# A change to a kernel

A Trainium2 kernel in Tile. Each change is traced through the code before it is run; then its result is given, and at the end why.

## The kernel

This version passes the check below. Parts that the changes do not touch are left out, as marked.

~~~python
from collections import deque
from contextlib import ExitStack, contextmanager
import concourse.bass as bass
import concourse.tile as tile
from concourse import mybir
from concourse.bass import ds
from concourse._compat import with_exitstack
from concourse.masks import make_identity
F32 = mybir.dt.float32
BF16 = mybir.dt.bfloat16
F16 = mybir.dt.float16
I32 = mybir.dt.int32
AF = mybir.ActivationFunctionType
OP = mybir.AluOpType
AX = mybir.AxisListType
ENG = mybir.EngineType
P = 128
EPS = 1e-5
class _Kernel:
    def __init__(self, ctx, tc, a, out):
        self.ctx, self.tc, self.nc, self.a, self.out = ctx, tc, tc.nc, a, out
        self.N, self.D = a["x"].shape
# ... lines 23 to 45 left out
        self.main = ctx.enter_context(tc.tile_pool(name="main", bufs=1))
        self.work = ctx.enter_context(tc.tile_pool(name="work", bufs=2))
        self.dram = ctx.enter_context(
            tc.tile_pool(name="dram", bufs=1, space=bass.MemoryType.DRAM)
        )
    @contextmanager
    def banks(self, **tags):
        with self.tc.tile_pool(name="psum", bufs=1, space=bass.MemoryType.PSUM) as pool:
            self.psum, self.tags = pool, tags
            yield
    def ps(self, tag, name, shape=(P, 512), dt=F32):
        return self.psum.tile(list(shape), dt, tag=tag, name=name, bufs=self.tags[tag])
    def ps_a(self, name):
        return self.ps("A", name, (P, 1024))
    def ps_b(self, name):
        return self.ps("B", name)
    def row_bcast(self, dst, src, n, offset=0):
        ap = bass.AP(tensor=src.tensor, offset=src.offset + offset, ap=[[0, P], [1, n]])
        self.nc.sync.dma_start(dst, ap)
    def load_values(self, row, engine, most):
        loads, values = self.nc.values_load_multi_w_load_instructions(
            row, engines=[engine], min_val=0, max_val=most,
            skip_runtime_bounds_check_because="the row is clamped", bass_reorder=False,
        )
        for ins in loads:
            self.tc.keep_in_program_order(ins)
        return values
    def constants(self):
        nc, c = self.nc, self.main
        self.ident = c.tile([P, P], F32, name="ident")
        make_identity(nc, self.ident)
        self.ones = c.tile([P, P], F32, name="ones")
        nc.vector.memset(self.ones, 1.0)
        self.before = c.tile([P, P], F32, name="before")
# ... lines 80 to 83 left out
        self.eps = c.tile([P, 1], F32, name="eps")
        nc.vector.memset(self.eps, EPS)
        assert self.EC <= 512 and self.MT <= 512 and self.half <= 2048
        nums = self.tc.tile_pool(name="nums", bufs=1)
        with nums as pool:
            iota_i = pool.tile([P, 512], I32, name="iota_i")
            nc.gpsimd.iota(iota_i, pattern=[[1, 512]], base=0, channel_multiplier=0)
            self.iota = c.tile([P, 512], F32, name="iota")
            nc.vector.tensor_copy(self.iota, iota_i)
        part_i = self.work.tile([P, 1], I32, name="part_i", bufs=1)
        nc.gpsimd.iota(part_i, pattern=[[1, 1]], base=0, channel_multiplier=1)
        self.pcols = c.tile([P, 3], F32, name="pcols")
# ... lines 96 to 98 left out
        self.norow = c.tile([P, 1], F32, name="norow")
# ... lines 100 to 103 left out
    def load_x(self):
        nc, NT = self.nc, self.NT
        self.x = self.main.tile([P, NT, self.D], F32, name="x")
        full = self.N // P
        nc.gpsimd.memset(self.x[:, NT - 1, :], 0.0)
        xr = self.a["x"][0 : full * P, :].rearrange("(t p) d -> p t d", p=P)
        for t in range(0, full, 6):
            e = min(full, t + 6)
            nc.sync.dma_start(self.x[:, t:e, :], xr[:, t:e, :])
        if full < NT:
            nc.sync.dma_start(self.x[: self.N - full * P, NT - 1, :], self.a["x"][full * P :, :])
    def layer_norm(self, name):
        xn = self.normed(name)
        self.norm_tiles(xn, 0, self.NT)
        return xn
    def normed(self, name):
        return self.main.tile([P, self.NT, self.D], F32, tag="xn", name=name)
    def norm_tiles(self, xn, t0, t1):
        nc = self.nc
        mv = self.work.tile([P, self.NT, 2], F32, name="ln_mv", bufs=2)
        for t in range(t0, t1):
            st = self.work.tile([P, 6], F32, name="ln_st", bufs=4)
            nc.vector.bn_stats(st, self.x[:, t, :])
            nc.vector.bn_aggr(mv[:, t, :], st)
        rs = self.work.tile([P, self.NT], F32, name="ln_rs", bufs=2)
# ... lines 129 to 135 left out
    def norm_pieces(self, xn, t0, t1):
        nc = self.nc
        n = t1 - t0
        mv = self.work.tile([P, self.NT, 2], F32, name="ln_mv", bufs=2)
        for t in range(t0, t1):
            st = self.work.tile([P, 6], F32, name="ln_st", bufs=4)
# ... lines 142 to 145 left out
        rs = self.work.tile([P, self.NT], F32, name="ln_rs", bufs=2)
# ... lines 147 to 155 left out
    def transposed(self, src, n, name, evac=None, pool=None):
        nc, c = self.nc, n // P
        pt = self.ps_b(f"ps_{name}")
        for i in range(c):
            nc.tensor.transpose(pt[:, i * P : (i + 1) * P], src[:, i * P : (i + 1) * P], self.ident)
        dst = (pool or self.work).tile([P, c, P], F32, tag=f"T{c}", name=name, bufs=3)
        (evac or nc.scalar.copy)(dst.rearrange("p c q -> p (c q)"), pt[:, :n])
        return dst
    def ranked(self, pool, key, nb, cols, tiles, name):
        nc = self.nc
        cum = pool.tile([P, nb, cols], F32, name=f"{name}_cum")
        cnt = pool.tile([P, nb], F32, name=f"{name}_cnt")
# ... lines 168 to 176 left out
        n_i = pool.tile([P, nb], I32, name=f"{name}_ni")
        nc.vector.tensor_scalar(n_i, ps2[:, :nb], float(P - 1), None, op0=OP.add)
        nc.vector.tensor_scalar(n_i, n_i, 7, None, op0=OP.logical_shift_right)
        n_f = pool.tile([P, nb], F32, name=f"{name}_nf")
        nc.vector.tensor_copy(n_f, n_i)
        end = pool.tile([P, nb], F32, name=f"{name}_end")
# ... lines 183 to 185 left out
        base = pool.tile([P, nb], F32, name=f"{name}_base")
# ... lines 187 to 193 left out
        bk = pool.tile([1, tiles], F32, name=f"{name}_bk")
# ... lines 195 to 202 left out
        rows, rest = divmod(self.E, EC)
# ... lines 204 to 215 left out
    def sort_constants(self, c):
        nc, EC, NT = self.nc, self.EC, self.NT
        NS, C, NK = self.NS, self.SC, self.NK
        def row(name, pattern, n, dt, base=0, mult=0):
            i = rows.tile([P, n], I32, tag="row_i", name=f"{name}_i", bufs=1)
            nc.gpsimd.iota(i, pattern=pattern, base=base, channel_multiplier=mult)
            t = c.tile([P, n], dt, name=name)
            nc.vector.tensor_copy(t, i)
            return t
        J, KC = self.SJ, NK // self.CH
        with self.tc.tile_pool(name="rows", bufs=1) as rows:
# ... lines 227 to 231 left out
        self.room = c.tile([P, NT], F32, name="room")
# ... lines 233 to 236 left out
        def starts(name, n, step):
            t = c.tile([P, n], F32, name=name)
            nc.gpsimd.memset(t, 1.0)
            nc.gpsimd.memset(t.rearrange("p (a b) -> p a b", b=step)[:, :, 0:1], 0.0)
            return t
# ... lines 242 to 244 left out
        self.before_h = c.tile([P, P], BF16, name="before_h")
        nc.vector.tensor_copy(self.before_h, self.before)
        self.ones_h = c.tile([P, P], BF16, name="ones_h")
        nc.vector.memset(self.ones_h, 1.0)
        self.ident_h = self.main.tile([P, P], F16, name="ident_h")
        nc.vector.tensor_copy(self.ident_h, self.ident)
    def edge_table(self, name, V):
        nc, CH, n = self.nc, self.CH, self.MT + self.OT
        trash = self.NS * P * (self.NK // CH)
        tab = self.dram.tile([n * P // CH + trash, CH * V], F16, name=f"{name}_tab")
        with self.tc.tile_pool(name=f"{name}_init", bufs=1) as pool:
            z = pool.tile([P, P * V], F16, name=f"{name}_z")
            nc.gpsimd.memset(z, 0.0)
            rows = tab[: n * P // CH, :].rearrange("(k a) c -> k (a c)", a=P // CH)
            for k in range(0, n, P):
                m = min(P, n - k)
                nc.sync.dma_start(rows[k : k + m, :], z[:m, :])
        return tab
    def zero_sums(self, name, W):
        nc = self.nc
        sums = self.dram.tile([self.NT, P, W], F32, name=name)
        with self.tc.tile_pool(name=f"{name}_init", bufs=1) as pool:
            z = pool.tile([P, 5, W], F32, name=f"{name}_z")
            nc.gpsimd.memset(z, 0.0)
            for b in range(0, self.NT, 5):
                n = min(5, self.NT - b)
                nc.sync.dma_start(sums[b : b + n].rearrange("b p w -> p b w"), z[:, :n, :])
        return sums
    def sort_edges(self, pool, rp, name, seg, other, value, bits, tab, help, roomy):
        nc, tc, EC, NT, MT, OT = self.nc, self.tc, self.EC, self.NT, self.MT, self.OT
        NS, C, NK, CH, J = self.NS, self.SC, self.NK, self.CH, self.SJ
        KC, PT = NK // CH, P // CH
        assert CH == 8 and PT == 16
        V = tab.shape[1] // CH
        st = {}
        def tl(shape, dt, nm, at=rp, **kw):
            return at.tile(shape, dt, name=f"{name}_{nm}", **kw)
        def tmp(dt, nm="tmp"):
            return rp.tile([P, EC], dt, tag="row", name=f"{name}_{nm}", bufs=16 if roomy else 7)
# ... lines 284 to 334 left out
            def small(nm, k=n, dt=F32):
                return tl([P, k], dt, nm)
            def bs(t):
                return t.rearrange("p (b s) -> p b s", s=NS)
            def sb(t):
                return t.rearrange("p (s b) -> p s b", b=NT)
# ... lines 341 to 471 left out
        def move(s, mp):
            pp, kp, dig, to = st["pp"], st["kp"], st["dig"], st["to"]
            ps = self.ps_b(f"{name}_mv")
            for j0 in range(0, C, J):
# ... lines 476 to 487 left out
                nc.vector.tensor_tensor(
                    rec, hk[:, :, None, :].to_broadcast([P, NK, V, J]),
                    dig[:, None, :, t0 : t0 + J].to_broadcast([P, NK, V, J]), op=OP.mult,
                )
                for j in range(J):
# ... lines 493 to 509 left out
        def load():
            nb, m = self.KB, MT // self.KB
            st["idx"] = self.main.tile([P, MT], I32, tag="idx", name=f"{name}_idx")
            st["row"] = self.main.tile([P, MT], F32, tag="row", name=f"{name}_row")
            st["val"] = self.main.tile([P, MT], F32, tag="val", name=f"{name}_val")
            wide = [
                self.dram.tile([MT // 2, 2 * P + 8], BF16, name=f"{name}_w{i}")
                for i in range(1 + (not bits))
            ]
            with tc.tile_pool(name=f"{name}_back", bufs=1) as bp:
                tk = bp.tile([P, nb, P, V], F16, name=f"{name}_tk")
                rows = tab[: MT * PT, :].rearrange("(k a) (e v) -> k (a e) v", a=PT, v=V)
                for i in range(nb):
                    ld = nc.sync.dma_start(tk[:m, i], rows[i * m : (i + 1) * m])
                    for s in sent:
                        tc.add_manual_dep(
# ... lines 526 to 531 left out
                def turned(v):
                    pt = self.ps("B", f"{name}_pt", (P, 1024), F16)
                    for i in range(nb):
                        nc.tensor.transpose(
                            pt[:, i * P : i * P + m], tk[:m, i, :, v], self.ident_h[:m, :m]
                        )
                    return pt[:, : nb * P].rearrange("p (i k) -> p i k", k=P)[:, :, :m]
                def kept(t):
                    return t.rearrange("p (i k) -> p i k", k=m)
                nc.vector.tensor_scalar(
                    kept(st["idx"]), turned(0), float(self.half), None, op0=OP.add
                )
                nc.vector.tensor_scalar(kept(st["row"]), turned(1), -1.0, None, op0=OP.add)
                for i, w in enumerate(wide):
                    wb = bp.tile([P, nb, P + 8], BF16, name=f"{name}_wb{i}")
# ... lines 547 to 551 left out
                if bits:
                    d = [bp.tile([P, MT], I32, name=f"{name}_d{v}") for v in range(3)]
# ... lines 554 to 560 left out
        st["more"] = self.main.tile([1, 1], I32, tag="more", name=f"{name}_more")
        st["buckets"] = self.dram.tile([4 * P, 1], I32, name=f"{name}_buckets")
        st["tab"], st["V"] = tab, V
        def ranking():
            yield from load_in()
            yield from places()
        return ranking(), [lambda mp, s=s: move(s, mp) for s in range(NS)], load
    def join_bits(self, out, d):
        nc = self.nc
        nc.vector.scalar_tensor_tensor(
            d[0], d[1], 11, d[0], op0=OP.logical_shift_left, op1=OP.bitwise_or
        )
        nc.vector.scalar_tensor_tensor(
            out, d[2], 22, d[0], op0=OP.logical_shift_left, op1=OP.bitwise_or
        )
    def parts(self, dst, src, tmp):
        nc = self.nc
        nc.vector.tensor_copy(dst[0], src)
        nc.vector.tensor_sub(tmp, src, dst[0])
        nc.vector.tensor_copy(dst[1], tmp)
        nc.vector.tensor_sub(tmp, tmp, dst[1])
        nc.vector.tensor_copy(dst[2], tmp)
    def edges_beyond(self, name, st, table, width, near, W, message, sums):
        nc, tc, V, nv = self.nc, self.tc, st["V"], near.shape[2]
        PT = P // self.CH
        more = nc.values_load(
# ... lines 587 to 592 left out
        with tc.If(more > 0):
            with tc.tile_pool(name=f"{name}_far", bufs=1) as pool:
                def tl(nm, shape, dt=F32):
                    return pool.tile([P] + shape, dt, name=f"{name}_{nm}")
                acc = tl("acc", [self.NB, W])
                nc.vector.memset(acc, 0.0)
                with tc.For_i(0, more) as k:
                    rec = tl("rec", [V], F16)
                    nc.sync.dma_start(rec, recs[ds(k, 1)].rearrange("o p v -> p (o v)"))
                    bk = pool.tile([1, 1], I32, name=f"{name}_b")
                    nc.sync.dma_start(bk, st["buckets"][ds(k, 1), :])
                    b = self.load_values(bk[0:1, 0:1], ENG.DVE, self.NB - 1)[0]
                    idx, row, val = tl("i", [1], I32), tl("r", [1]), tl("v", [1])
                    nc.vector.tensor_scalar(idx, rec[:, 0:1], float(self.half), None, op0=OP.add)
                    nc.vector.tensor_scalar(row, rec[:, 1:2], -1.0, None, op0=OP.add)
                    if V == 5:
                        d = tl("d", [3], I32)
# ... lines 610 to 617 left out
                    )
                    oh = tl("oh", [P])
                    nc.vector.tensor_scalar(oh, self.iota[:, :P], row, None, op0=OP.is_equal)
                    pt = self.ps_b("ps_far")
                    nc.tensor.transpose(pt[:, :P], oh, self.ident)
                    oht = tl("oht", [P])
                    nc.vector.tensor_copy(oht, pt[:, :P])
                    mine = tl("mine", [1, nv])
                    nc.vector.tensor_copy(mine, near[:, ds(b, 1), :])
                    pn = self.ps_b("ps_far")
                    nc.tensor.matmul(pn[:, :nv], oht, mine[:, 0, :], start=True, stop=True)
                    msg = message(pool, rows, pn[:, :nv], val, oh)
                    pm = self.ps_b("ps_far")
                    nc.tensor.matmul(pm[:, :W], oh, msg, start=True, stop=True)
                    nc.vector.tensor_tensor(
                        acc[:, ds(b, 1), :], acc[:, ds(b, 1), :], pm[:, None, :W], op=OP.add
                    )
                nc.sync.dma_start(sums.rearrange("b p w -> p b w"), acc[:, : self.NT, :])
    def edge_groups(self):
        out = []
        for b, n in enumerate(self.tiles):
            for j in range(0, n, self.GRP):
                m = min(self.GRP, n - j)
                assert m % 2 == 0
                out.append((b, self.first[b] + j, m, j == 0, j + m == n))
        return out
    def edges(
        self, pool, st, table, width, into, near, others, messages, W, sums, finish,
        fill=(), prepare=None,
    ):
        nc, tc, G = self.nc, self.tc, self.GRP
        nv = near.shape[3]
        hold = self.ps("hold", "ps_hold")
        numbers = hold[:, :256]
        nc.vector.tensor_copy(numbers, self.iota[:, :256])
        self.numbers, self.weights_ps = numbers, hold[:, 256:]
        groups = self.edge_groups()
        wide, live, more, bank, closers = {}, {}, {}, {}, []
        self.queue = deque([fill] if fill else [])
        def piece(most):
            while self.queue and most > 0:
                cost = next(self.queue[0], None)
                if cost is None:
                    self.queue.popleft()
                else:
                    most -= cost
        def spread(g):
            b, k, n, head = groups[g][:4]
            wide[g] = []
            for i, w in enumerate(st["wide"]):
                t = pool.tile([P, G // 2, 2 * P + 8], BF16, name=f"wide{i}", bufs=3)
                src = w[k // 2 : (k + n) // 2, :].rearrange("(o k) r -> o (k r)", o=1)
                nc.sync.dma_start(
                    t[:, : n // 2, :].rearrange("p k r -> p (k r)"),
                    src.to_broadcast([P, n // 2 * (2 * P + 8)]),
                )
                wide[g].append(t[:, : n // 2, : 2 * P])
            if head:
                more[b] = pool.tile([P, W], F32, name="more")
                nc.sync.dma_start(more[b], sums[b])
        def gather(g):
            k, n = groups[g][1:3]
            rows = pool.tile([P, G, into], F32, name="rows", bufs=self.rows_bufs)
            for j in range(n):
                nc.gpsimd.indirect_dma_start(
                    out=rows[:, j, :width], out_offset=None, in_=table,
                    in_offset=bass.IndirectOffsetOnAxis(
                        ap=st["idx"][:, k + j : k + j + 1], axis=0
                    ),
                )
            return rows
        def hots(g):
            b, k, n = groups[g][:3]
            sh = [P, n, P]
            made = []
            for i, (at, _) in enumerate([(self.pcol1, None)] + others):
                t = pool.tile([P, G // 2, 2 * P], BF16, name=f"hot{i}", bufs=2)
                nc.vector.tensor_scalar(
                    t[:, : n // 2, :], wide[g][min(i, 1)], at, None, op0=OP.is_equal
                )
                made.append(t)
            del wide[g]
            oh = pool.tile([P, G, P], F32, name="oh", bufs=self.oh_bufs)
            nc.vector.tensor_tensor(
                oh[:, :n, :], numbers[:, None, :P].to_broadcast(sh),
                st["row"][:, k : k + n, None].to_broadcast(sh), op=OP.is_equal,
            )
            pe = self.ps("near", "ps_near")
            picks = [near[:, b]] + [v for _, v in others]
            for j in range(n):
                for i, (t, v) in enumerate(zip(made, picks)):
                    nc.tensor.matmul(
                        pe[:, j * 3 * nv : (j + 1) * 3 * nv],
                        t[:, j // 2, j % 2 * P : (j % 2 + 1) * P],
                        v.rearrange("p q v -> p (q v)"),
                        start=(i == 0), stop=(i == len(picks) - 1),
                    )
            return oh, pe
        def message(g):
            b, k, n, head, last = groups[g]
            rows, oh, pe = live.pop(g)
            own = pool.tile([P, G, nv], F32, name="near", bufs=3)
            nc.vector.tensor_reduce(
                own[:, :n, :],
                pe[:, : n * 3 * nv].rearrange("p (j q v) -> p j v q", q=3, v=nv), AX.X, OP.add,
            )
            oh, msg = messages(k, n, rows, own, oh)
            if head:
                bank[b] = self.ps("sums", "ps_sums")
            for j in range(n):
                nc.tensor.matmul(
                    bank[b][:, :W], oh[:, j, :], msg[:, j, :],
                    start=(head and j == 0), stop=(last and j == n - 1),
                )
        def close(b):
            acc = pool.tile([P, W], F32, name="acc")
            nc.vector.tensor_add(acc, bank.pop(b)[:, :W], more.pop(b))
            yield from finish(b, acc)
        def go_on():
            for c in list(closers):
                if next(c, self) is self:
                    closers.remove(c)
# ... lines 740 to 761 left out
    def heads_features(self):
        nc, a, NT, D = self.nc, self.a, self.NT, self.D
        H, _, O = a["L0_gnn_Ws"].shape
        self.H, self.O = H, O
        HO, C = H * O, D // P
# ... lines 767 to 769 left out
        aw = small.tile([P, H, awl], F32, name="aw")
        self.row_bcast(aw.rearrange("p h o -> p (h o)"), a["L0_gnn_aw"], H * awl)
        self.aw = aw
        self.ab = small.tile([P, H], F32, name="ab")
        self.row_bcast(self.ab, a["L0_gnn_ab"], H)
        self.table0 = self.dram.tile([self.NP, self.W0], F32, name="table0")
        self.near0 = self.main.tile([P, self.NB, H], F32, name="near0")
        nc.vector.memset(self.near0, 0.0)
        with self.tc.tile_pool(name="feat", bufs=2) as pool:
            w = pool.tile([P, C, HO + 2 * H], F32, name="w_feat", bufs=1)
            bias = pool.tile([P, HO + 2 * H], F32, name="b_feat", bufs=1)
            self.row_bcast(bias[:, :HO], a["L0_gnn_bs"], HO)
            for c in range(C):
                nc.sync.dma_start(
# ... lines 784 to 786 left out
            tmp = pool.tile([P, H, O], F32, name="w_tmp")
            for dst in [w[:, c, :] for c in range(C)] + [bias]:
                for i, lo in enumerate((O, 0)):
                    nc.vector.tensor_mul(
# ... lines 791 to 797 left out
            for t0 in range(0, NT, 5):
                f = pool.tile([P, 5, HO + 2 * H], F32, name="f0")
                n = min(5, NT - t0)
                for t in range(t0, t0 + n):
                    xt = self.transposed(xn[:, t, :], D, "x_t")
                    pf = self.ps_b("ps_f0")
                    for c in range(C):
# ... lines 805 to 807 left out
                        )
                    nc.vector.tensor_add(f[:, t - t0, :], pf[:, : HO + 2 * H], bias)
                nc.vector.tensor_copy(self.near0[:, t0 : t0 + n, :], f[:, :n, HO + H :])
                nc.sync.dma_start(t0v[:, t0 : t0 + n, :], f[:, :n, : self.W0])
    def heads_edges(self, st, fill, done):
        nc, NT, H, O, G, MT = self.nc, self.NT, self.H, self.O, self.GRP, self.MT
        HO, W = H * O, self.W0
        def own_part(own, val, ap):
            for h in range(H):
                nc.vector.tensor_scalar(
                    ap(own, h), val, self.aw[:, h, 2 * O : 2 * O + 1],
                    self.ab[:, h : h + 1], op0=OP.mult, op1=OP.add,
                )
        def far(pool, rows, near, val, oh):
            s = pool.tile([P, H], F32, name="far_s0")
            own_part(s, val, lambda t, h: t[:, h : h + 1])
            nc.vector.tensor_add(s, s, near)
            nc.vector.tensor_add(s, s, rows[:, HO:])
            nc.vector.tensor_scalar(s, s, -1.0 / 20.0, 0.0, op0=OP.mult, op1=OP.min)
            msg = pool.tile([P, W], F32, name="far_m0")
            nc.scalar.activation(msg[:, HO:], s, AF.Exp)
            nc.vector.tensor_tensor(
                msg[:, :HO].rearrange("p (h o) -> p h o", o=O),
                rows[:, :HO].rearrange("p (h o) -> p h o", o=O),
                msg[:, HO:, None].to_broadcast([P, H, O]), op=OP.mult,
            )
            return msg
        self.edges_beyond("s0", st, self.table0, W, self.near0, W, far, self.sums0)
        with self.tc.tile_pool(name="edge0", bufs=2) as pool:
            near = pool.tile([P, NT, 3, H], BF16, name="near0p", bufs=1)
            tmp = pool.tile([P, NT, H], F32, name="near0t", bufs=1)
            self.parts([near[:, :, q, :] for q in range(3)], self.near0[:, :NT, :], tmp)
            own = pool.tile([P, MT, H], F32, name="own", bufs=1)
            own_part(own, st["val"], lambda t, h: t[:, :, h])
            def messages(k, n, rows, near, oh):
                s = pool.tile([P, G, H], F32, name="s0")
                s = s[:, :n, :]
                nc.vector.tensor_add(s, near[:, :n, :], rows[:, :n, HO:])
                nc.vector.tensor_add(s, s, own[:, k : k + n, :])
                nc.vector.tensor_scalar(s, s, -1.0 / 20.0, 0.0, op0=OP.mult, op1=OP.min)
                msg = pool.tile([P, G, W], F32, name="msg0", bufs=3)
                w = self.weights_ps[:, : n * H].rearrange("p (j h) -> p j h", h=H)
                nc.scalar.activation(w, s, AF.Exp)
                nc.scalar.activation(msg[:, :n, HO:], s, AF.Exp)
                nc.vector.tensor_tensor(
                    msg[:, :n, :HO].rearrange("p j (h o) -> p j h o", o=O),
                    rows[:, :n, :HO].rearrange("p j (h o) -> p j h o", o=O),
                    w[:, :, :, None].to_broadcast([P, n, H, O]), op=OP.mult,
                )
                return oh, msg
            def finish(b, acc):
                if b == NT - 1:
                    nc.vector.tensor_scalar(acc[:, HO:], acc[:, HO:], self.norow, None, op0=OP.add)
                r = pool.tile([P, H], F32, name="r0")
                nc.vector.reciprocal(r, acc[:, HO:])
                v = acc[:, :HO].rearrange("p (h o) -> p h o", o=O)
                nc.vector.tensor_tensor(v, v, r[:, :, None].to_broadcast([P, H, O]), op=OP.mult)
                nc.vector.tensor_add(self.x[:, b, :], self.x[:, b, :], acc[:, :HO])
                self.queue.append(done(b))
                yield
            self.edges(
                pool, st, self.table0, W, W, near, [], messages, W, self.sums0, finish, fill
            )
    def gate(self, pool):
        nc, a, NT, D = self.nc, self.a, self.NT, self.D
        NE = a["L0_ffn_w1"].shape[0]
        C = D // P
        assert NT * NE <= 512
        self.xtab = self.dram.tile([self.NP, D], F32, name="xtab")
        xv = self.xtab.rearrange("(t p) d -> p t d", p=P)
        gw = pool.tile([P, C, NE], F32, name="gw")
        nc.sync.dma_start(gw, a["L0_ffn_gate_w"].rearrange("(c p) e -> p c e", p=P))
        self.gate_b = pool.tile([P, NE], F32, name="gb")
        self.row_bcast(self.gate_b, a["L0_ffn_gate_b"], NE)
        self.logits = pool.tile([P, NT, NE], F32, name="logits")
# ... lines 883 to 907 left out
    def experts(self, fill, done):
        nc, tc, a, NT, D = self.nc, self.tc, self.a, self.NT, self.D
        NE, _, HID = a["L0_ffn_w1"].shape
        C, HC = D // P, HID // P
        RT = (2 * self.NP + NE * (P - 1)) // P
        J = self.SJ
        with tc.tile_pool(name="moe", bufs=2) as pool:
            xtab, pr = self.xtab, self.logits
            ytab = self.dram.tile([P * RT, D], F32, name="ytab")
            sh = [P, NT, NE]
            def big(name):
                return pool.tile(sh, F32, name=name, bufs=1)
            def col(name, dt=F32):
                return pool.tile([P, NT], dt, name=name, bufs=1)
            def wide(v):
                return v[:, :, None].to_broadcast(sh)
            m = col("m")
            nc.vector.tensor_reduce(m, pr, AX.X, OP.max)
# ... lines 926 to 929 left out
            nc.vector.tensor_mul(pr, pr, wide(m))
            ie = self.iota[:, None, :NE].to_broadcast(sh)
            hot, top = [], []
            tmp = big("tmp")
            for i in range(2):
                v, ix, oh = col(f"top{i}"), col(f"ix{i}"), big(f"hot{i}")
                nc.vector.tensor_reduce(v, pr, AX.X, OP.max)
                nc.vector.tensor_tensor(tmp, pr, wide(v), op=OP.is_lt)
# ... lines 938 to 941 left out
                nc.vector.tensor_scalar(ix, ix, float(NE - 1), None, op0=OP.min)
                nc.vector.tensor_tensor(oh, ie, wide(ix), op=OP.is_equal)
                if i == 0:
                    nc.vector.scalar_tensor_tensor(
                        pr, oh, -2.0, pr, op0=OP.mult, op1=OP.add
                    )
                hot.append(oh)
                top.append(v)
            gs = col("gs")
# ... lines 951 to 958 left out
            NC = 2 * NT
            ni = pool.tile([P, RT * J], I32, name="num_ri", bufs=1)
            nc.gpsimd.iota(ni, pattern=[[1, RT], [0, J]], base=0, channel_multiplier=0)
            num_r = pool.tile([P, RT, J], F16, name="num_r", bufs=1)
            nc.vector.tensor_copy(num_r.rearrange("p r j -> p (r j)"), ni)
            ti = pool.tile([P, 2, NT], I32, name="tok_i", bufs=1)
            nc.gpsimd.iota(ti, pattern=[[0, 2], [P, NT]], base=0, channel_multiplier=1)
            tok = pool.tile([P, NC], F16, name="tok", bufs=1)
            nc.vector.tensor_scalar(
                tok, ti.rearrange("p i t -> p (i t)"), -float(self.half), None, op0=OP.add
            )
            lo = pool.tile([P, NC], F16, name="lo", bufs=1)
            hi = pool.tile([P, NC], F16, name="hi", bufs=1)
            pi = pool.tile([P, NC], I32, name="place", bufs=1)
# ... lines 973 to 978 left out
            bits = pool.tile([P, NC], I32, name="place_b", bufs=1)
            nc.vector.tensor_scalar(bits, pi, P - 1, None, op0=OP.bitwise_and)
            nc.vector.tensor_copy(lo, bits)
            bits = pool.tile([P, NC], I32, name="place_c", bufs=1)
# ... lines 983 to 985 left out
            for j0 in range(0, NC, J):
                n = min(J, NC - j0)
                hp = pool.tile([P, P, J], F16, name="who_p")
                nc.vector.tensor_tensor(
                    hp[:, :, :n], self.num_p[:, :, :n],
                    lo[:, None, j0 : j0 + n].to_broadcast([P, P, n]), op=OP.is_equal,
                )
                hk = pool.tile([P, RT, J], F16, name="who_k")
                nc.vector.tensor_tensor(
                    hk[:, :, :n], num_r[:, :, :n],
                    hi[:, None, j0 : j0 + n].to_broadcast([P, RT, n]), op=OP.is_equal,
                )
                nc.vector.tensor_tensor(
                    hk[:, :, :n], hk[:, :, :n],
                    tok[:, None, j0 : j0 + n].to_broadcast([P, RT, n]), op=OP.mult,
                )
                for j in range(n):
# ... lines 1003 to 1006 left out
            who = pool.tile([P, RT], I32, name="who", bufs=1)
            nc.vector.tensor_scalar(who, pw[:, :RT], float(self.half), None, op0=OP.add)
            expert = pool.tile([1, RT], I32, name="expert", bufs=1)
            nc.vector.tensor_copy(expert, bk)
            live = {}
            def come(k):
                e = self.load_values(expert[0:1, k : k + 1], ENG.SP, NE - 1)[0]
                w12 = pool.tile([P, 2, C, HID], F32, name="w12", bufs=3)
# ... lines 1015 to 1019 left out
                w3 = pool.tile([P, HC, D], F32, name="w3", bufs=4)
# ... lines 1021 to 1023 left out
                xg = pool.tile([P, D], F32, name="xg", bufs=4)
# ... lines 1025 to 1029 left out
            def hidden(k):
# ... lines 1031 to 1038 left out
                hid = pool.tile([P, HID], F32, name="hid")
# ... lines 1040 to 1042 left out
            def turned(k):
                w3, hid = live.pop(k)
                live[k] = w3, self.transposed(hid, HID, "h_t", pool=pool)
            def result(k):
                w3, ht = live.pop(k)
                py = self.ps_b("ps_y")
                for c in range(HC):
                    nc.tensor.matmul(
                        py[:, :D], ht[:, c, :], w3[:, c, :], start=(c == 0), stop=(c == HC - 1)
                    )
                y = pool.tile([P, D], F32, name="y")
                nc.vector.tensor_copy(y, py[:, :D])
                nc.scalar.dma_start(ytab[k * P : (k + 1) * P, :], y)
# ... lines 1056 to 1068 left out
            for t in range(NT):
                for i in range(2):
                    yg = pool.tile([P, D], F32, name="yg", bufs=6)
# ... lines 1072 to 1080 left out
    def relations_features(self):
        nc, a, NT, D = self.nc, self.a, self.NT, self.D
        C = D // P
        R = a["L1_gnn_rel_emb"].shape[0]
        self.R, self.W1 = R, D + 1
        W3 = a["L1_gnn_W3"].shape[0]
        self.table1 = self.dram.tile([self.NP, D + 1], F32, name="table1")
        self.near1 = self.main.tile([P, self.NB, 1], F32, name="near1")
        nc.vector.memset(self.near1, 0.0)
        RC = -(-R // P)
        self.rel_w = self.main.tile([P, RC, D + 1], F32, name="rel_w")
        nc.vector.memset(self.rel_w[:, :, D:], 1.0)
        self.rel_p = self.main.tile([P, RC, 3, 1], BF16, name="rel_p")
        self.rel_s = self.main.tile([P, R], F32, name="rel_s")
        with self.tc.tile_pool(name="rel", bufs=2) as pool:
            wv = pool.tile([P, W3 // P], F32, name="wv", bufs=1)
            with self.tc.tile_pool(name="rel_a", bufs=1) as ap:
                w3 = ap.tile([P, W3 // P, W3], F32, name="w3a")
                nc.sync.dma_start(w3, a["L1_gnn_W3"].rearrange("(c p) j -> p c j", p=P))
                av = ap.tile([P, W3], F32, name="av")
# ... lines 1101 to 1106 left out
            wx = pool.tile([P, C, D + 2], F32, name="wx", bufs=1)
# ... lines 1108 to 1112 left out
            rt = pool.tile([P, C, R], F32, name="rt", bufs=1)
            for r0 in range(0, R, P):
                n = min(P, R - r0)
                re = pool.tile([P, D], F32, name="re")
# ... lines 1117 to 1123 left out
            for r0 in range(0, R, P):
# ... lines 1125 to 1138 left out
                rs = pool.tile([P, 2], F32, name="rs")
# ... lines 1140 to 1145 left out
            for c in range(C):
                nc.tensor.matmul(
                    ps[:, :R], wv[:, 2 * C + c : 2 * C + c + 1].to_broadcast([P, P]), rt[:, c, :],
                    start=(c == 0), stop=(c == C - 1),
                )
# ... lines 1151 to 1154 left out
            def done(b):
# ... lines 1156 to 1160 left out
                f = pool.tile([P, 5, D + 2], F32, name="f1")
# ... lines 1162 to 1173 left out
    def relations_edges(self, st):
        nc, a, NT, D, R, G, MT = self.nc, self.a, self.NT, self.D, self.R, self.GRP, self.MT
        C = D // P
        W, R0 = D + 1 + R, D + 1
        def weight(al, s, t):
            nc.vector.scalar_tensor_tensor(s, s, 0.01, s, op0=OP.mult, op1=OP.max)
            nc.scalar.activation(al, s, AF.Exp)
            nc.vector.reciprocal(t, al)
            nc.vector.tensor_mul(al, al, t)
        def far(pool, rows, near, val, oh):
            msg = pool.tile([P, W], F32, name="far_m1")
            s = pool.tile([P, 3], F32, name="far_s1")
            nc.vector.scalar_tensor_tensor(
                msg[:, R0:], self.iota[:, :R], val, self.rel_s,
                op0=OP.is_equal, op1=OP.mult, accum_out=s[:, 0:1],
            )
            nc.vector.tensor_add(s[:, 0:1], s[:, 0:1], near)
            nc.vector.tensor_add(s[:, 0:1], s[:, 0:1], rows[:, D:])
            weight(s[:, 1:2], s[:, 0:1], s[:, 2:3])
            nc.vector.tensor_scalar(msg[:, R0:], self.iota[:, :R], val, None, op0=OP.is_equal)
            nc.vector.tensor_copy(msg[:, :R0], rows)
            nc.vector.tensor_scalar(oh, oh, s[:, 1:2], None, op0=OP.mult)
            return msg
        self.edges_beyond("s1", st, self.table1, R0, self.near1, W, far, self.sums1)
        with self.tc.tile_pool(name="edge1", bufs=2) as pool:
            near = pool.tile([P, NT, 3, 1], BF16, name="near1p", bufs=1)
            tmp = pool.tile([P, NT, 1], F32, name="near1t", bufs=1)
            self.parts([near[:, :, q, :] for q in range(3)], self.near1[:, :NT, :], tmp)
            lw = pool.tile([P, C, 2, D], F32, name="lw", bufs=1)
            for i, w in enumerate(("L1_gnn_loop_weight", "L1_gnn_evolve_loop_weight")):
                nc.sync.dma_start(lw[:, :, i, :], a[w].rearrange("(c p) d -> p c d", p=P))
            def prepare(k, n, rows):
                sh = [P, n, R]
                nc.vector.tensor_tensor(
                    rows[:, :n, R0:], self.numbers[:, None, :R].to_broadcast(sh),
                    st["val"][:, k : k + n, None].to_broadcast(sh), op=OP.is_equal,
                )
            def messages(k, n, rows, near, oh):
                s = pool.tile([P, 3, G], F32, name="s1")
                nc.vector.tensor_add(s[:, 0, :n], near[:, :n, 0], rows[:, :n, D])
                weight(s[:, 1, :n], s[:, 0, :n], s[:, 2, :n])
                ow = pool.tile([P, G, P], F32, name="ohw", bufs=3)
                for j in range(n):
                    nc.scalar.activation(
                        ow[:, j, :], oh[:, j, :], AF.Copy, scale=s[:, 1, j : j + 1]
                    )
                return ow, rows
            def finish(t, acc):
                yield
                pt = self.ps_b("ps_cnt")
                rc = [(r0, min(P, R - r0)) for r0 in range(0, R, P)]
                ct = pool.tile([P, len(rc), P], F32, name="ct")
                for i, (r0, n) in enumerate(rc):
                    nc.tensor.transpose(
                        pt[:n, i * P : (i + 1) * P], acc[:, R0 + r0 : R0 + r0 + n], self.ident
                    )
                for i, (r0, n) in enumerate(rc):
                    nc.scalar.copy(ct[:n, i, :], pt[:n, i * P : (i + 1) * P])
                ht = self.transposed(self.h1[:, t, :], D, "x_t")
                yield
                yield
                pr = self.ps_b("ps_rel")
                for i, (r0, n) in enumerate(rc):
                    nc.tensor.matmul(
                        pr[:, : D + 1], ct[:n, i, :], self.rel_w[:n, i, :],
                        start=(i == 0), stop=(i == len(rc) - 1),
                    )
                pw = self.ps_b("ps_loop")
                for c in range(C):
                    nc.tensor.matmul(
                        pw[:, : 2 * D], ht[:, c, :], lw[:, c].rearrange("p i d -> p (i d)"),
                        start=(c == 0), stop=(c == C - 1),
                    )
                yield
                xt = self.x[:, t, :]
                v = pool.tile([P, D], F32, name="agg")
                nc.vector.tensor_add(v, acc[:, :D], pr[:, :D])
                nc.vector.scalar_tensor_tensor(xt, v, 0.0, xt, op0=OP.max, op1=OP.add)
                has = pool.tile([P, 2], F32, name="has")
                nc.vector.tensor_scalar(has[:, 0:1], pr[:, D : D + 1], 0.0, None, op0=OP.is_gt)
                nc.vector.tensor_scalar(has[:, 1:2], pr[:, D : D + 1], 0.0, None, op0=OP.is_le)
                for i in range(2):
                    nc.vector.scalar_tensor_tensor(
                        xt, pw[:, i * D : (i + 1) * D], has[:, i : i + 1], xt,
                        op0=OP.mult, op1=OP.add,
                    )
                self.queue.append(self.route(t))
            others = [(self.pcols[:, 1 + i : 2 + i], self.rel_p[:, i]) for i in range(-(-R // P))]
            self.edges(
                pool, st, self.table1, R0, W, near, others, messages, W, self.sums1, finish,
                prepare=prepare,
            )
    def router(self, pool):
        nc, a, N, NT, D = self.nc, self.a, self.N, self.NT, self.D
        HID = a["L1_ffn_w1"].shape[1]
        C, HC = D // P, HID // P
        w1 = pool.tile([P, C, HID], F32, name="w1", bufs=1)
        nc.sync.dma_start(w1, a["L1_ffn_w1"].rearrange("(c p) h -> p c h", p=P))
        w2 = pool.tile([P, HC, D], F32, name="w2", bufs=1)
        nc.sync.dma_start(w2, a["L1_ffn_w2"].rearrange("(c p) d -> p c d", p=P))
        b2 = pool.tile([P, D], F32, name="b2", bufs=1)
        self.row_bcast(b2, a["L1_ffn_b2"], D)
        b1r = pool.tile([HC, P], F32, name="b1r", bufs=1)
# ... lines 1277 to 1279 left out
        b1 = pool.tile([P, HC], F32, name="b1", bufs=1)
        nc.vector.tensor_copy(b1, pb[:, :HC])
        self.ffn_w = w1, w2, b1, b2
        wr = pool.tile([P, D], F32, name="wr")
        self.row_bcast(wr, a["L1_ffn_wr"], D)
        br = pool.tile([P, 1], F32, name="br")
        self.row_bcast(br, a["L1_ffn_br"], 1)
        wc = pool.tile([P, NT], F32, name="wc")
        wrow = pool.tile([P, NT * P], F32, name="wrow")
        after = pool.tile([P, P], F32, name="after")
# ... lines 1290 to 1294 left out
        rank = pool.tile([P, NT, 3 + len(ends)], F32, name="rank")
        nc.vector.memset(rank, 0.0)
        z = self.h1
        def count(t, s, e, op, i):
            if e > s:
                cmp = pool.tile([P, NT * P], BF16, name="cmp")
                nc.vector.tensor_scalar(
                    cmp[:, s:e], wrow[:, s:e], wc[:, t : t + 1], None, op0=op, op1=OP.add,
                    accum_out=rank[:, t, i : i + 1],
                )
        def route(b):
# ... lines 1306 to 1311 left out
            for t in range(t0, t1):
                junk = pool.tile([P, D], F32, name="junk")
# ... lines 1314 to 1319 left out
            for t in range(t0, t1, 4):
                n = min(4, t1 - t)
                pw = self.ps_b("ps_row")
                for j in range(n):
                    nc.tensor.transpose(
                        pw[:, j * P : (j + 1) * P],
                        wc[:, t + j : t + j + 1].to_broadcast([P, P]), self.ident,
                    )
                nc.scalar.copy(wrow[:, t * P : (t + n) * P], pw[:, : n * P])
# ... lines 1329 to 1334 left out
            for t in range(t0, t1):
# ... lines 1336 to 1338 left out
                eq = pool.tile([P, P], F32, name="eq")
                nc.vector.scalar_tensor_tensor(
                    eq[:, : hi - lo], wrow[:, lo:hi], wc[:, t : t + 1], after[:, : hi - lo],
                    op0=OP.is_equal, op1=OP.mult, accum_out=rank[:, t, 2:3],
                )
                yield 2.2
        self.route, self.rank, self.wc = route, rank, wc
    def depths(self):
        nc, a, N, NT, D = self.nc, self.a, self.N, self.NT, self.D
        HID = a["L1_ffn_w1"].shape[1]
        C, HC = D // P, HID // P
        kk = max(1, int(0.5 * N))
        kk = kk - 1 if kk > 1 else 1
        with self.tc.tile_pool(name="ffn", bufs=2) as pool:
            w1, w2, b1, b2 = self.ffn_w
            z, wc = self.h1, self.wc
            cf = pool.tile([P, NT], F32, name="cf", bufs=1)
            nc.vector.tensor_reduce(cf, self.rank, AX.X, OP.add)
            nc.vector.scalar_tensor_tensor(cf, cf, float(kk), wc, op0=OP.is_lt, op1=OP.mult)
            for t0 in range(0, NT, 4):
                nt = min(4, NT - t0)
                zt = pool.tile([P, C, 512], F32, name="zt4")
# ... lines 1361 to 1367 left out
                h = pool.tile([P, HC, 512], F32, name="h4")
                for f in range(HC):
# ... lines 1370 to 1375 left out
                    nc.scalar.activation(
                        h[:, f, : nt * P], ph[:, : nt * P], AF.Gelu_apprx_tanh, bias=b1[:, f : f + 1]
                    )
                for i in range(nt):
# ... lines 1380 to 1386 left out
                    o = pool.tile([P, D], F32, name="o", bufs=3)
# ... lines 1388 to 1394 left out
    def run(self):
# ... lines 1396 to 1398 left out
        self.ones_row = self.main.tile([P, self.EC], F32, name="ones_row")
# ... lines 1400 to 1402 left out
        general = dict(A=2, B=4)
        at_edges = dict(near=2, sums=2, hold=1, B=3)
        with tc.tile_pool(name="sort_c", bufs=1) as consts:
            with self.banks(**general):
                self.sort_constants(consts)
                with tc.tile_pool(name="sort0", bufs=1) as pool:
                    with tc.tile_pool(name="rank0", bufs=1) as rank:
# ... lines 1410 to 1416 left out
                    with tc.tile_pool(name="move0", bufs=1) as moves:
# ... lines 1418 to 1423 left out
            with tc.tile_pool(name="sort1", bufs=1) as pool:
                with self.banks(**at_edges), tc.tile_pool(name="rank1", bufs=1) as rank:
# ... lines 1426 to 1428 left out
                    )
                    self.rows_bufs, self.oh_bufs = 3, 3
                    self.heads_edges(st, ranking, self.gate(pool))
                with self.banks(**general):
                    features = self.relations_features()
                    with tc.tile_pool(name="move1", bufs=1) as moves:
# ... lines 1435 to 1437 left out
        with tc.tile_pool(name="route", bufs=1) as pool:
# ... lines 1439 to 1445 left out
def kernel_body(ctx: ExitStack, tc: tile.TileContext, a: dict, out: bass.AP):
    _Kernel(ctx, tc, a, out).run()
_INS = [
# ... lines 1449 to 1455 left out
_OUTS = [((3125, 256), "float32")]
def kernel(**inputs):
# ... lines 1458 to 1464 left out
    for name in _INS:
        v = _np.ascontiguousarray(inputs[name])
        arrays[f"in_{name}_dram"] = v
        args[name] = nc.dram_tensor(
# ... lines 1469 to 1471 left out
    for i, (shape, dtype) in enumerate(_OUTS):
        dt = _mybir.dt.from_np(_np.dtype(dtype))
        outs.append(nc.dram_tensor(f"out_{i}_dram", shape, dt, kind="ExternalOutput").ap())
# ... lines 1475 to 1480 left out
~~~

## The check

Each version is built for the chip and then run in the instruction-level simulator with its race detector on. The run must end, and the outputs must be finite and agree with the reference within bounds. A version can fail by a data race, a semaphore race, a deadlock, NaN or inf, wrong values, a read of memory that it has not written, or a refusal by the build. The simulator fills memory that was never written with NaN and refuses most reads of bytes that still belong to an earlier tile. Tile gives a tile its slot at its first write; tiles of one tag take their slots in the order in which the code first writes them, while other ready work may be reordered; a deadlock over slots is found when the kernel is built.

## Change 1, to the kernel above

~~~diff
--- before.py
+++ after.py
@@ -697,11 +697,12 @@
                 )
                 made.append(t)
             del wide[g]
-            oh = pool.tile([P, G, P], F32, name="oh", bufs=self.oh_bufs)
-            nc.vector.tensor_tensor(
-                oh[:, :n, :], numbers[:, None, :P].to_broadcast(sh),
-                st["row"][:, k : k + n, None].to_broadcast(sh), op=OP.is_equal,
-            )
+            far = pool.tile([P, G, P], F32, name="off", bufs=2)
+            for j in range(n):
+                nc.scalar.activation(
+                    far[:, j, :], self.iota[:, :P], AF.Abs, scale=-1.0,
+                    bias=st["row"][:, k + j : k + j + 1],
+                )
             pe = self.ps("near", "ps_near")
             picks = [near[:, b]] + [v for _, v in others]
             for j in range(n):
@@ -712,7 +713,7 @@
                         v.rearrange("p q v -> p (q v)"),
                         start=(i == 0), stop=(i == len(picks) - 1),
                     )
-            return oh, pe
+            return far, pe
         def message(g):
             b, k, n, head, last = groups[g]
             rows, oh, pe = live.pop(g)
@@ -839,7 +840,9 @@
             self.parts([near[:, :, q, :] for q in range(3)], self.near0[:, :NT, :], tmp)
             own = pool.tile([P, MT, H], F32, name="own", bufs=1)
             own_part(own, st["val"], lambda t, h: t[:, :, h])
-            def messages(k, n, rows, near, oh):
+            def messages(k, n, rows, near, off):
+                oh = pool.tile([P, G, P], F32, name="oh", bufs=self.oh_bufs)
+                nc.scalar.activation(oh[:, :n, :], off[:, :n, :], AF.Relu, bias=1.0, scale=-1.0)
                 s = pool.tile([P, G, H], F32, name="s0")
                 s = s[:, :n, :]
                 nc.vector.tensor_add(s, near[:, :n, :], rows[:, :n, HO:])
@@ -1212,10 +1215,12 @@
                 s = pool.tile([P, 3, G], F32, name="s1")
                 nc.vector.tensor_add(s[:, 0, :n], near[:, :n, 0], rows[:, :n, D])
                 weight(s[:, 1, :n], s[:, 0, :n], s[:, 2, :n])
+                nc.vector.tensor_scalar(s[:, 2, :n], s[:, 1, :n], -1.0, None, op0=OP.mult)
                 ow = pool.tile([P, G, P], F32, name="ohw", bufs=3)
                 for j in range(n):
                     nc.scalar.activation(
-                        ow[:, j, :], oh[:, j, :], AF.Copy, scale=s[:, 1, j : j + 1]
+                        ow[:, j, :], oh[:, j, :], AF.Relu,
+                        bias=s[:, 1, j : j + 1], scale=s[:, 2, j : j + 1],
                     )
                 return ow, rows
             def finish(t, acc):
~~~

### Trace

1. The diff, hunk by hunk.
- `hots`: the DVE one-hot into `oh` (read from `numbers` in PSUM) goes. A tile `far = pool.tile([P, G, P], F32, name="off", bufs=2)` is written by `n` ACT activations `AF.Abs`, reading `self.iota[:, :P]` with `st["row"]` as bias.
- `hots` return: `far, pe` in place of `oh, pe`.
- Heads `messages`: the last argument is renamed `off`. An `oh` tile with `bufs=self.oh_bufs` is written by ACT `AF.Relu` with `bias=1.0, scale=-1.0`.
- Relations `messages`: a DVE op fills `s[:, 2, :n]` with minus the weight. The `ow` activations become `AF.Relu` with bias `s[:, 1]` and scale `s[:, 2]`.

2. Does the first formula give a distance? ACT computes `func(scale * in + bias)`, as the Trainium skill's ScalarE page on activation LUTs states. With scale -1 and bias `row` this is |row - q| for q = 0..127. Row 0 gives 0, 1, ..., 127; row 64 gives 0 at q = 64; row 127 gives 0 at q = 127. A padding record is zero in the table (`nc.gpsimd.memset(z, 0.0)`), and `nc.vector.tensor_scalar(kept(st["row"]), turned(1), -1.0, ...)` makes its row -1, so the distances are 1..128. All are small integers, exact in fp32, and no column of a padding edge is 0.

3. Are the operands written and legal? `self.iota` is a `[P, 512]` F32 tile filled by `nc.vector.tensor_copy(self.iota, iota_i)`, of which 128 columns are read. `st["row"]` is `[P, MT]` F32, and `kept` covers `(p i k)` with k = m = MT // KB and i = KB, so MT columns, the row view that the old code also took slices from. Column `k + j` is `[P, 1]`, the pointer form a bias may take. Input, bias and output are SBUF, and ACT reads and writes SBUF.

4. Heads: is `oh` still a one-hot? `relu(1 - off)` is 1 at distance 0, 0 at 1, and 0 for 2..128 because the sum is negative. A padding edge yields all zeros, as `is_equal` did. `off[:, :n, :]` is read whole; the loop `for j in range(n)` wrote j = 0 to n - 1, so no unwritten slice at a short last group. The immediate bias 1.0 is legal for ACTIVATE on the same skill page. `return oh, msg` hands out the local one-hot, and `oh, msg = messages(k, n, rows, own, oh)` rebinds it before `nc.tensor.matmul(bank[b][:, :W], oh[:, j, :], ...)`. The raw distance therefore never reaches the sums matmul in heads.

5. Relations: what does `ow` hold? `weight` leaves al = exp(s) * (1/exp(s)) in `s[:, 1]`, about 1 and positive for finite s. Then `s[:, 2]` = -al exactly. At distance 0 the sum is al; at distance 1 it is -al + al = 0, with one rounding and thus exact; at 128 it is -127 al, clipped to 0. That equals `oh * al`. A negative al would break the clip, but a product of an exponential and its reciprocal has no negative value.

6. Does overwriting `s[:, 2]` destroy something live? It was `t`, written by `nc.vector.reciprocal(t, al)` and last read in `nc.vector.tensor_mul(al, al, t)`. The new op follows on the same engine, reads `s[:, 1]` just written, and feeds ACT. A skill page warns that DVE program order alone does not make a read-after-write safe; Tile inserts the semaphore from its access history for each of these tile accesses. The next `s1` tile gets a slot only after the last `ow` activation has read both columns. Closed there.

7. Does `bufs=2` on "off" lock up? One `off` lives from `hots(g)` to the last ACT read in `message(g)`. The companion `pe` has `near=2` banks and spans from `hots(g)` to the `tensor_reduce` in `message(g)`. So a third `off` and a third `pe` are both waiting on `message(g)`. The `off` is held somewhat longer: in heads until the Relu, in relations until the `ow` loop.

8. Could those later readers wait on `hots(g+2)`? In heads the Relu needs an `oh` slot of 3, freed by the sums matmuls of `message(g-3)`. In relations `ow` needs a slot of `ohw`, 3 again, and the weights, which need `own` from `pe` of g and `rows` of g. None of these names a later group. The group driver (lines 740 to 761) is left out; the printed dependencies hold no cycle.

9. What goes with the removed DVE block? It was the reader of `numbers` in `hots`. `hold` is still written by `nc.vector.tensor_copy(numbers, self.iota[:, :256])`; `prepare` still reads `self.numbers`, and `weights_ps` still uses the other 256 columns. The new Abs takes SBUF instead, so ACT adds no PSUM access and no bank conflict. The unused `sh` does no harm.

10. Space. Relations loses the `oh` tag (bufs not printed there) and gains 2 * G * 512 bytes of `off`. Heads keeps three `oh` and gains 1024 * G bytes per partition: 4 KiB for G = 4, 8 KiB for G = 8. G and EC are set in lines left out, so the total cannot be formed. This is the one open item.

11. Other users of the old one-hot: `edges_beyond` builds its own `oh` with `is_equal` and passes it to the `far` functions; the local name `far` in `hots` shadows nothing there. The near matmuls use `made`, untouched.

12. Weighing. The arithmetic is exact in both layers, every new read has a writer, and the slots form no cycle. The riskiest new access is the `off` read in relations by Relu with the negated weight, closed by `nc.vector.tensor_scalar(s[:, 2, :n], s[:, 1, :n], -1.0, ...)` on a positive weight. A refusal for lack of SBUF in the heads phase remains possible but is shown by no printed line. The forecast is that the version passes.

Verdict before the run: it passes the check (chance of passing: 77 in 100).

### Result

The version passed the check. It also gave the right result on a Trainium2 chip.

## Why change 1 passed

A near version produced NaN or inf:

~~~text
NonfiniteError: r0_2534 has 32256 nonfinite elements, 98.4375%
~~~

From that version to this one:

~~~diff
--- before.py
+++ after.py
@@ -701,5 +701,6 @@
             for j in range(n):
                 nc.scalar.activation(
-                    far[:, j, :], self.iota[:, :P], AF.Abs, bias=st["row"][:, k + j : k + j + 1]
+                    far[:, j, :], self.iota[:, :P], AF.Abs, scale=-1.0,
+                    bias=st["row"][:, k + j : k + j + 1],
                 )
             pe = self.ps("near", "ps_near")
~~~

The easiest thing to break is the sign inside the distance. ACT computes `func(scale * in + bias)` (the Trainium skill's ScalarE page), so `AF.Abs` on `self.iota` with bias `row` is |row - q| only with `scale=-1.0`. The heads' Relu, `bias=1.0, scale=-1.0`, then gives 1 at q = row and 0 elsewhere, exact for these integers.

The near version lacks `scale=-1.0`, so it forms |q + row|. Row 0 still hits q = 0. A padding record, row -1, hits q = 1. Rows 1 to 127 hit no column. The denominators `acc[:, HO:]` then stay 0 on partitions 2 to 127, unless the far sums in `more` add something, and `nc.vector.reciprocal(r, acc[:, HO:])` makes inf.

The message fits: `r0_2534` carries the name of that `r0` tile, and 32256 of 32768 is 98.4375%, which is 126 of 128. That the two finite partitions are 0 and 1 is likely; the message gives only the count. The 32768 elements fit the next read of `r` in `finish`, `r[:, :, None].to_broadcast([P, H, O])`, which covers P * H * O = 128 * 256 elements rather than the `[P, H]` shape. The rule comes from a skill page and the code; the message confirms the effect.

In relations, `bias=s[:, 1, j : j + 1]` with the negated weight cancels exactly at distance 1, and the weight is positive, so the clip is sound there.

The trace in hindsight. Step 2 decided it: with scale -1 the distance is 0 at q = row, and padding row -1 gives 1..128. Steps 4 and 5 carry that through both Relus. Step 6 is false in "The next `s1` tile gets a slot only after the last `ow` activation": the pool `edge1` has `bufs=2` and `s1` sets no own count, so the next tile takes the other slot and the one after it waits. The conclusion stands. Step 12 placed the greatest risk at the negated weight; the near version broke at the Abs scale of step 2. Step 8 rested partly on the left-out group driver and step 10 on the unprinted G. The pass settles both doubts: no slot cycle and enough SBUF.

To carry over. When a comparison mask is rebuilt from activations, evaluate scale times input plus bias for several rows and the padding value, and check that every partition still receives its own 1 before a reciprocal of the sums.
